# A change to a kernel

A Trainium2 kernel in Tile for eight cores. Each change is traced through the code before it is run; then its result is given, and at the end why.

## The inputs

From the reference program:

~~~python
kernel_name = 'mk_adaln_d1_jaxref_r8_e8062f'
~~~

The reference program's inputs, by name, type and shape, before any split over the cores:

~~~text
L0_attn_src: bfloat16 [4, 1024, 128]
L0_attn_ln1_g: bfloat16 [128]
L0_attn_ln1_b: bfloat16 [128]
L0_attn_ln2_g: bfloat16 [128]
L0_attn_ln2_b: bfloat16 [128]
L0_attn_W1: bfloat16 [128, 512]
L0_attn_b1: bfloat16 [512]
L0_attn_W2: bfloat16 [512, 128]
L0_attn_b2: bfloat16 [128]
L0_ffn_gate_w: bfloat16 [8, 128]
L0_ffn_w1: bfloat16 [8, 512, 128]
L0_ffn_b1: bfloat16 [8, 512]
L0_ffn_w2: bfloat16 [8, 128, 512]
L0_ffn_b2: bfloat16 [8, 128]
L0_ffn_sw1: bfloat16 [512, 128]
L0_ffn_sb1: bfloat16 [512]
L0_ffn_sw2: bfloat16 [128, 512]
L0_ffn_sb2: bfloat16 [128]
L0_c: bfloat16 [4, 128]
L0_wmod: bfloat16 [128, 768]
~~~

## The kernel

This version passes the check below.

~~~python
import numpy as np
import ml_dtypes
from concourse import bass, mybir
from concourse.libnrt import (
    PhysicalAddress,
    get_dma_mask_from_physical,
    logical_to_physical_core_id,
)
BF = mybir.dt.bfloat16
F32 = mybir.dt.float32
I32 = mybir.dt.int32
ACT = mybir.ActivationFunctionType
OP = mybir.AluOpType
AX = mybir.AxisListType
ET = mybir.EngineType
def input_shard_spec():
    return {
        "L0_attn_src": (("core_a", "core_b"), None, None),
        "L0_c": (("core_a", "core_b"), None),
    }
def _consts():
    ident = np.eye(128, dtype=np.float32)
    a = np.arange(128)[:, None]
    b = np.arange(64)[None, :]
    band = ((b <= a) & (a <= b + 64)).astype(np.float32)
    perm = np.zeros((2, 128, 128), np.float32)
    nsum = np.zeros((2, 128, 128), np.float32)
    for t in range(2):
        for gg in range(2):
            for r in range(32):
                perm[t, 32 * (2 * t + gg) + r, 64 * gg + r] = 1.0
            for i in range(4):
                head = 4 * (2 * t + gg) + i
                nsum[t, 8 * head : 8 * head + 8, 64 * gg + 32 + i] = -1.0
    mean = np.eye(128, dtype=np.float32)
    mean[127, :] = -1.0
    mean[:, 127] = 0.0
    wide = np.concatenate([ident, band, -1.0e30 * (1.0 - band), perm[0], perm[1], nsum[0], nsum[1], mean], axis=1)
    r = np.arange(128)
    cols = np.zeros((128, 12), np.float32)
    for gg in range(2):
        for i in range(4):
            q = r - 64 * gg
            cols[:, 4 * gg + i] = ((q >= 8 * i) & (q < 8 * i + 8)) | (q == 32 + i)
    q = r % 64
    cols[:, 8] = q < 32
    cols[:, 9] = (q >= 32) & (q < 36)
    cols[:, 10] = r < 127
    cols[:, 11] = r == 127
    par = np.zeros((2, 128, 10), np.float32)
    for h in range(2):
        t = 64 * np.arange(8)[None, :] + np.arange(128)[:, None]
        ok = (t >= 32) & (t < 544)
        if h == 1:
            ok |= t < 32
        else:
            ok |= t >= 544
        par[h, :, :8] = ok
        par[h, :, 8] = h
        par[h, :, 9] = 1 - h
    wide = np.concatenate([wide.astype(ml_dtypes.bfloat16), cols.view(ml_dtypes.bfloat16)], axis=1)
    return wide, par.reshape(256, 10)
def kernel(tc, ins, outs):
    nc = tc.nc
    V, S, G, T, Y = nc.vector, nc.scalar, nc.gpsimd, nc.tensor, nc.sync
    out = outs[0]
    wide_np, par_np = _consts()
    wide_d = nc.inline_tensor(wide_np, name="k_wide")
    par_d = nc.inline_tensor(par_np, name="k_par")
    x = ins["L0_attn_src"].rearrange("b s d -> (b s) d")
    pid = V.partition_id()
    hb = pid % 2
    with (
        tc.sbuf_pool(name="sb", bufs=1) as sb,
        tc.psum_pool(name="ps", bufs=1) as ps,
    ):
        BUFS = {"big": 2, "hd": 2, "o": 1, "y": 1, "tp0": 1, "tp1": 1}
        def bank(shape, tag, dt=F32):
            return ps.tile(shape, dt, name="ps_" + tag, tag=tag, bufs=BUFS[tag])
        def tp_tile(h, shape):
            return bank(shape, "tp%d" % h, BF)
        xm = sb.tile([128, 4, 128], BF, name="xm")
        xnh = sb.tile([128, 128], BF, name="xnh")
        ones = sb.tile([128, 128], BF, name="ones")
        xa = sb.tile([128, 8, 128], BF, name="xa")
        xh = sb.tile([64, 128], BF, name="xh")
        par2 = sb.tile([128, 2, 10], F32, name="par2")
        par = sb.tile([128, 10], F32, name="par")
        wide = sb.tile([128, 920], BF, name="wide")
        kc = sb.tile([128, 10], F32, name="kc")
        onec = sb.tile([128, 1], BF, name="onec")
        SEL = sb.tile([128, 2, 2, 128], BF, name="SEL")
        ccol = sb.tile([128, 1], BF, name="ccol")
        wmod = sb.tile([128, 768], BF, name="wmod")
        rst = sb.tile([128, 128], BF, name="rst")
        bz = sb.tile([128, 9, 512], BF, name="bz")
        zero = sb.tile([128, 512], BF, name="zero")
        b2a = sb.tile([128, 128], BF, name="b2a")
        b2r = sb.tile([128, 128], BF, name="b2r")
        g2b = sb.tile([128, 2, 128], BF, name="g2b")
        W1 = sb.tile([128, 512], BF, name="W1")
        W2 = sb.tile([128, 4, 128], BF, name="W2")
        w1T = sb.tile([128, 9, 512], BF, name="w1T")
        w2T = sb.tile([128, 4, 9, 128], BF, name="w2T")
        every = sb.tile([128, 7, 2, 2, 128], BF, name="every")
        G.memset(kc[:, 0:1], float(np.exp(-1.0)))
        G.memset(kc[:, 1:2], 1e-5)
        G.memset(kc[:, 2:4], -0.5)
        for k, v in enumerate((1.0, 0.0, 1.0, 0.0, 1.44, 0.09)):
            G.memset(kc[:, 4 + k : 5 + k], v)
        G.memset(onec[:], 1.0)
        G.memset(xnh[:], 0.0)
        for t_ in (b2a, b2r, rst):
            G.memset(t_[:], 0.0)
        V.memset(bz[:], 0.0)
        G.memset(zero[:], 0.0)
        G.memset(ones[:], 1.0)
        G.memset(SEL[:], 0.0)
        S.preload_act_table_set("natural_log_exp_and_others")
        def row(name):
            return ins[name].rearrange("(a d) -> a d", a=1)
        Y.dma_start(out=xa[:], in_=x.rearrange("(i p) d -> p i d", p=128))
        Y.dma_start(out=xh[:], in_=x[480:544, :])
        Y.dma_start(out=par2[:], in_=par_d.rearrange("(h p) n -> p h n", h=2))
        S.dma_start(out=ccol[:], in_=ins["L0_c"].rearrange("a (p o) -> p (a o)", o=1))
        S.dma_start(out=wmod[:], in_=ins["L0_wmod"][:, :])
        S.dma_start(out=wide[:], in_=wide_d[:, :])
        def load_w1(lo, hi):
            src = ins["L0_ffn_sw1"][:, :] if lo == 8 else ins["L0_ffn_w1"][lo:hi].rearrange("e f d -> (e f) d")
            Y.dma_start_transpose(out=w1T[:, lo:hi, :].rearrange("p e f -> p (e f)").unsqueeze(1), in_=src)
        def load_w2(lo, hi):
            src = ins["L0_ffn_sw2"][:, :] if lo == 8 else ins["L0_ffn_w2"][lo:hi].rearrange("e d f -> (e d) f")
            Y.dma_start_transpose(out=w2T[:, :, lo:hi, :].rearrange("p c e d -> p c (e d)"), in_=src)
        load_w1(8, 9)
        load_w1(0, 2)
        Y.dma_start(out=bz[127:128, 8, :], in_=row("L0_ffn_sb1"))
        Y.dma_start(out=bz[127:128, 0:8, :], in_=ins["L0_ffn_b1"].rearrange("(a e) f -> a e f", a=1))
        load_w2(8, 9)
        Y.dma_start(out=g2b[:, 0, :], in_=ins["L0_attn_ln2_g"][:].partition_broadcast(128))
        Y.dma_start(out=g2b[:, 1, :], in_=ins["L0_attn_ln2_b"][:].partition_broadcast(128))
        Y.dma_start(out=b2a[0:8, :], in_=ins["L0_ffn_b2"][:, :])
        Y.dma_start(out=b2a[8:9, :], in_=row("L0_ffn_sb2"))
        Y.dma_start(out=b2r[0:1, :], in_=row("L0_attn_b2"))
        Y.dma_start(out=rst[0:1, :], in_=row("L0_attn_ln1_g"))
        Y.dma_start(out=rst[1:2, :], in_=row("L0_attn_ln1_b"))
        Y.dma_start(out=rst[2:10, :], in_=ins["L0_ffn_gate_w"][:, :])
        Y.dma_start(out=rst[10:14, :], in_=ins["L0_attn_b1"].rearrange("(c p) -> c p", p=128))
        Y.dma_start(out=W1[:], in_=ins["L0_attn_W1"][:, :])
        Y.dma_start(out=W2[:], in_=ins["L0_attn_W2"].rearrange("(c p) d -> p c d", p=128))
        load_w2(0, 2)
        load_w1(2, 8)
        load_w2(2, 8)
        cols = wide[:, 896:920].bitcast(F32)
        mean = wide[:, 768:896]
        ident = wide[:, 0:128]
        band = wide[:, 128:192]
        negb = wide[:, 192:256]
        perm = [wide[:, 256:384], wide[:, 384:512]]
        nsum = [wide[:, 512:640], wide[:, 640:768]]
        def rstd(out_, var):
            S.activation(out=out_, in_=var, func=ACT.Ln, bias=kc[0 : out_.shape[0], 1:2])
            S.activation(out=out_, in_=out_, func=ACT.Exp, scale=-0.5)
        def stats(mv, src, name):
            p = src.shape[0]
            st = sb.tile([128, 6], F32, name=name)
            V.bn_stats(out=st[0:p, :], in_=src)
            V.bn_aggr(out=mv, in_=st[0:p, :])
        th = sb.tile([128, 1], F32, name="th")
        sil = sb.tile([128, 3], BF, name="sil")
        mv1 = sb.tile([128, 5, 2], F32, name="mv1")
        rs1 = sb.tile([128, 5], F32, name="rs1")
        nm1 = sb.tile([128, 5], F32, name="nm1")
        st1 = sb.tile([128, 5, 6], F32, name="st1")
        xn = sb.tile([128, 4, 128], BF, name="xn")
        cs = sb.tile([128, 4], F32, name="cs")
        halo = sb.tile([128, 2, 2], F32, name="halo")
        lim = sb.tile([128, 2], F32, name="lim")
        okb = sb.tile([128, 2], BF, name="okb")
        oki = sb.tile([1, 1], I32, name="oki")
        hT = [sb.tile([128, 320], BF, name="hT%d" % h) for h in range(2)]
        sq = [sb.tile([128, 256], BF, name="sq%d" % h) for h in range(2)]
        rows = sb.tile([128, 2, 128], F32, name="rows")
        arow = sb.tile([128, 2, 128], F32, name="arow")
        G.tensor_tensor(out=th[:], in0=kc[:, 0:1], in1=ccol[:], op=OP.pow)
        def warm(n, w=512, tag="hd"):
            wp = bank([128, 512], tag)
            for _ in range(n):
                T.matmul(wp[:, 0:w], lhsT=zero[:, 0:128], rhs=zero[:, 0:w], start=True, stop=True)
        with tc.manual_schedule(engines={ET.DVE, ET.Activation, ET.PE}):
            V.memset(mv1[:, 4, :], 1.0)
            V.tensor_copy(out=xm[:], in_=xa[:, bass.ds(hb * 4, 4), :])
            V.bn_stats(out=st1[:, 0, :], in_=xm[:, 0, :])
            V.bn_stats(out=st1[:, 1, :], in_=xm[:, 1, :])
            V.tensor_scalar(out=th[:], in0=th[:], scalar1=1.0, scalar2=None, op0=OP.add)
            V.bn_stats(out=st1[0:64, 4, :], in_=xh[:])
            V.reciprocal(out=th[:], in_=th[:])
            V.bn_stats(out=st1[:, 2, :], in_=xm[:, 2, :])
            V.tensor_tensor(out=sil[:, 0:1], in0=ccol[:], in1=th[:], op=OP.mult)
            V.tensor_tensor(out=th[:], in0=ccol[:], in1=th[:], op=OP.mult)
            V.bn_stats(out=st1[:, 3, :], in_=xm[:, 3, :])
            V.tensor_tensor(out=th[:], in0=th[:], in1=sil[:, 0:1], op=OP.subtract)
            V.bn_aggr(out=mv1[:, 0, :], in_=st1[:, 0, :])
            V.bn_aggr(out=mv1[:, 1, :], in_=st1[:, 1, :])
            V.tensor_copy(out=sil[:, 1:2], in_=th[:])
            V.bn_aggr(out=mv1[0:64, 4, :], in_=st1[0:64, 4, :])
            V.bn_aggr(out=mv1[:, 2, :], in_=st1[:, 2, :])
            V.tensor_tensor(out=sil[:, 2:3], in0=th[:], in1=sil[:, 1:2], op=OP.subtract)
            V.bn_aggr(out=mv1[:, 3, :], in_=st1[:, 3, :])
            rstd(rs1[:], mv1[:, :, 1])
            modp = bank([128, 4], "o")
            for k, src in enumerate((1, 0, 4, 3)):
                for q in range(3):
                    T.matmul(modp[:, k : k + 1], lhsT=wmod[:, 128 * src : 128 * src + 128], rhs=sil[:, q : q + 1], start=(q == 0), stop=(q == 2))
            V.tensor_copy(out=par[:], in_=par2[:, bass.ds(hb, 1), :].rearrange("p a n -> p (a n)"))
            V.scalar_tensor_tensor(out=nm1[:], in0=mv1[:, :, 0], scalar=-1.0, in1=rs1[:], op0=OP.mult, op1=OP.mult)
            V.tensor_scalar(out=xn[:, 0, :], in0=xm[:, 0, :], scalar1=mv1[:, 0, 0:1], scalar2=rs1[:, 0:1], op0=OP.subtract, op1=OP.mult)
            V.tensor_scalar(out=xn[:, 1, :], in0=xm[:, 1, :], scalar1=mv1[:, 1, 0:1], scalar2=rs1[:, 1:2], op0=OP.subtract, op1=OP.mult)
            for i in (2, 3):
                S.activation(out=xn[:, i, :], in_=xm[:, i, :], func=ACT.Identity, scale=rs1[:, i : i + 1], bias=nm1[:, i : i + 1])
            V.tensor_tensor(out=cs[:], in0=modp[:], in1=kc[:, 4:8], op=OP.add)
            V.tensor_scalar(out=xnh[0:64, :], in0=xh[:], scalar1=mv1[0:64, 4, 0:1], scalar2=rs1[0:64, 4:5], op0=OP.subtract, op1=OP.mult)
            V.tensor_tensor(out=lim[:], in0=cs[:, 0:2], in1=cs[:, 0:2], op=OP.mult)
            V.tensor_tensor(out=okb[:], in0=lim[:], in1=kc[:, 8:10], op=OP.is_le)
            Mx = sb.tile([128, 128], BF, name="Mx")
            G.tensor_scalar(out=Mx[:], in0=mean, scalar1=cs[:, 2:3], scalar2=None, op0=OP.mult)
            G.tensor_copy(out=Mx[:, 127:128], in_=cs[:, 3:4])
            for s_ in range(2):
                V.tensor_scalar(out=halo[:, s_, :], in0=cs[:, 0:2], scalar1=par[:, 8 + s_ : 9 + s_], scalar2=None, op0=OP.mult)
            okp = bank([128, 1], "y")
            tp = tp_tile(0, [128, 640])
            tph = tp[:, 512:640]
            for i in range(2):
                T.transpose(tp[:, 128 * i : 128 * i + 128], xn[:, i, :], ident)
            T.transpose(tph, xnh[:], ident)
            T.transpose(tp[:, 256:384], xn[:, 2, :], ident)
            T.matmul(okp[:], lhsT=okb[:, 0:1].to_broadcast([128, 128]), rhs=onec[:], start=True, stop=False)
            T.matmul(okp[:], lhsT=okb[:, 1:2].to_broadcast([128, 128]), rhs=onec[:], start=False, stop=True)
            T.transpose(tp[:, 384:512], xn[:, 3, :], ident)
            warm(2)
            tphs = tph[:, bass.ds(32 - hb * 32, 32)]
            V.tensor_copy(out=oki[:], in_=okp[0:1, :])
            V.tensor_scalar(out=hT[0][:, 32:320], in0=tp[:, 0:288], scalar1=cs[:, 0:1], scalar2=cs[:, 1:2], op0=OP.mult, op1=OP.add)
            V.tensor_scalar(out=hT[0][:, 0:32], in0=tphs, scalar1=halo[:, 0, 0:1], scalar2=halo[:, 0, 1:2], op0=OP.mult, op1=OP.add)
            V.tensor_tensor(out=sq[0][:], in0=hT[0][:, 32:288], in1=hT[0][:, 32:288], op=OP.mult)
            S.activation(out=sq[1][:], in_=tp[:, 256:512], func=ACT.Square, scale=cs[:, 0:1], bias=cs[:, 1:2])
            S.activation(out=hT[1][:, 0:288], in_=tp[:, 224:512], func=ACT.Identity, scale=cs[:, 0:1], bias=cs[:, 1:2])
            ops0 = [bank([128, 320], "big") for _ in range(2)]
            for t in range(2):
                T.matmul(ops0[t][:], lhsT=perm[t], rhs=hT[0][:], start=True, stop=False)
            warm(1, 256)
        def fold(e, tag):
            wp = bank([128, 512], tag)
            T.matmul(wp[:], lhsT=Mx[:], rhs=w1T[:, e, :], start=True, stop=True)
            return wp
        def fold2(e, tag):
            wp = bank([128, 512], tag)
            T.matmul(wp[:], lhsT=ident, rhs=bz[:, e, :], start=True, stop=False)
            T.matmul(wp[:], lhsT=Mx[:], rhs=w1T[:, e, :], start=False, stop=True)
            return wp
        def folded2(e, wp):
            S.copy(out=w1T[:, e, :], in_=wp[:])
        def folded(e, wp):
            V.tensor_tensor(out=w1T[:, e, :], in0=wp[:], in1=bz[:, e, :], op=OP.add)
        okr = nc.values_load(oki[0:1, 0:1], engines=[ET.PE, ET.DVE, ET.Pool], min_val=0, max_val=256)
        with tc.If(okr < 256):
            hm = sb.tile([128, 16], F32, name="hm")
            V.tensor_reduce(out=hm[:], in_=ident.rearrange("p (h d) -> p h d", d=8), axis=AX.X, op=OP.add)
            neg = sb.tile([128, 192], F32, name="neg")
            G.memset(neg[:], 0.0)
            G.affine_select(out=neg[:], in_=neg[:], pattern=[[1, 192]], compare_op=OP.is_ge, fill=-3.0e38, base=0, channel_multiplier=-1)
            G.affine_select(out=neg[:], in_=neg[:], pattern=[[-1, 192]], compare_op=OP.is_ge, fill=-3.0e38, base=64, channel_multiplier=1)
            for h in range(2):
                for i in range(2):
                    mx = sb.tile([128, 16], F32, name="mx", tag="mx", bufs=2)
                    for hd in range(16):
                        hq = sb.tile([128, 128], BF, name="hq", tag="hq", bufs=2)
                        V.tensor_scalar(out=hq[:], in0=hT[h][:, 32 + 128 * i : 160 + 128 * i], scalar1=hm[:, hd : hd + 1], scalar2=None, op0=OP.mult)
                        sc = bank([128, 192], "hd")
                        T.matmul(sc[:], lhsT=hq[:], rhs=hT[h][:, 128 * i : 128 * i + 192], start=True, stop=True)
                        sm = sb.tile([128, 192], F32, name="sm", tag="sm", bufs=2)
                        V.tensor_tensor(out=sm[:], in0=sc[:], in1=neg[:], op=OP.add)
                        V.tensor_reduce(out=mx[:, hd : hd + 1], in_=sm[:], axis=AX.X, op=OP.max)
                    mf = sb.tile([128, 16, 8], BF, name="mf", tag="mf", bufs=2)
                    V.memset(mf[:], 0.0)
                    V.tensor_copy(out=mf[:, :, 0], in_=mx[:])
                    mt = tp_tile(1, [128, 128])
                    T.transpose(mt[:], mf[:].rearrange("p h d -> p (h d)"), ident)
                    V.tensor_copy(out=sq[h][:, 128 * i : 128 * i + 128], in_=mt[:])
        mv2 = [sb.tile([128, 2, 2], F32, name="mv2%d" % h) for h in range(2)]
        KA = [sb.tile([128, 2, 320], BF, name="KA%d" % h) for h in range(2)]
        QR = [sb.tile([128, 2, 256], BF, name="QR%d" % h) for h in range(2)]
        QX = [sb.tile([128, 2, 8, 256], BF, name="QX%d" % h) for h in range(2)]
        VW = [sb.tile([128, 4, 16, 9], BF, name="VW%d" % h) for h in range(2)]
        def keys(h, t, src):
            S.activation(out=KA[h][:, t, :], in_=src[:], func=ACT.Identity, scale=cols[:, 8:9], bias=cols[:, 9:10])
        def expand(h, i):
            if h == 0 and i == 7:
                S.activation(out=QX[h][:, :, i, :], in_=QR[h][:], func=ACT.Identity, scale=cols[:, i : i + 1])
            else:
                V.tensor_scalar(out=QX[h][:, :, i, :], in0=QR[h][:], scalar1=cols[:, i : i + 1], scalar2=None, op0=OP.mult)
        def values_t(h):
            tpv = tp_tile(1 - h, [128, 4, 128])
            for j in range(4):
                T.transpose(tpv[:, j, :], hT[h][:, 64 * j : 64 * j + 128], ident)
            return tpv
        def values(h, tpv):
            V.tensor_copy(out=VW[h][:, :, :, 0:8], in_=tpv[:].rearrange("p j (h d) -> p j h d", d=8))
            G.tensor_copy(out=VW[h][:, :, :, 8], in_=par[:, 4 * h : 4 * h + 4].unsqueeze(2).to_broadcast([128, 4, 16]))
        def score(h, u):
            j, t = divmod(u, 2)
            big = bank([128, 8, 64], "hd" if (h, u) in ((0, 3), (0, 5), (0, 7), (1, 2)) else "big")
            pe_mask = True
            T.matmul(big[:], lhsT=KA[h][:, t, 64 * j : 64 * j + 128], rhs=QX[h][:, t, :, 64 * j : 64 * j + 64], start=True, stop=not pe_mask)
            P2 = sb.tile([128, 8, 64], BF, name="P2", tag="P2", bufs=6)
            if pe_mask:
                T.matmul(big[:], lhsT=ident, rhs=negb.unsqueeze(1).to_broadcast([128, 8, 64]), start=False, stop=True)
                S.activation(out=P2[:], in_=big[:], func=ACT.Exp)
            else:
                P = sb.tile([128, 8, 64], BF, name="P", tag="P", bufs=3)
                S.activation(out=P[:], in_=big[:], func=ACT.Exp)
                V.tensor_tensor(out=P2[:], in0=P[:], in1=band.unsqueeze(1).to_broadcast([128, 8, 64]), op=OP.mult)
            return P2
        def weigh(h, u, P2, oT):
            j, t = divmod(u, 2)
            for i in range(4):
                pr = 4 * t + i
                T.matmul(
                    oT[:, j % 2, pr, :],
                    lhsT=P2[:, 2 * i : 2 * i + 2, :].rearrange("p a q -> p (a q)"),
                    rhs=VW[h][:, j, 2 * pr : 2 * pr + 2, :].rearrange("p a d -> p (a d)"),
                    start=True, stop=True,
                )
        def normalise(h, ti, oT):
            n = normal(h, ti, oT)
            next(n)
            return next(n)
        def normal(h, ti, oT):
            rden = sb.tile([128, 2, 8, 2], F32, name="rden%d%d" % (h, ti))
            att = sb.tile([128, 2, 8, 2, 8], BF, name="att%d%d" % (h, ti))
            o5 = oT[:].rearrange("p w a (b d) -> p w a b d", d=9)
            V.reciprocal(out=rden[:], in_=o5[:, :, :, :, 8])
            yield
            for w in range(2):
                V.tensor_tensor(out=att[:, w], in0=o5[:, w, :, :, 0:8], in1=rden[:, w].unsqueeze(3).to_broadcast([128, 8, 2, 8]), op=OP.mult)
            yield att
        def merge(h, ti, att, y1):
            T.matmul(y1[:, ti, :], lhsT=hT[h][:, 32 + 128 * ti : 160 + 128 * ti], rhs=ident, start=True, stop=False)
            for hp in range(2):
                dst = y1[:, ti, :].rearrange("p (a b d) -> p a b d", b=2, d=8)[:, :, hp, :]
                for w in range(2):
                    T.matmul(dst, lhsT=SEL[:, w, hp, :], rhs=att[:, w, :, hp, :], start=False, stop=(w == 1 and hp == 1))
            if h == 0:
                stats(mv2[h][:, ti, :], y1[:, ti, :], "st2%d%d" % (h, ti))
        def rstd2(out_, mv, name):
            if name.endswith("0"):
                return rstd(out_, mv[:, :, 1])
            ve = sb.tile([128, 2], F32, name=name)
            G.tensor_scalar(out=ve[:], in0=mv[:, :, 1], scalar1=1e-5, scalar2=None, op0=OP.add)
            G.tensor_tensor(out=out_, in0=ve[:], in1=kc[:, 2:4], op=OP.pow)
        acc = [sb.tile([128, 2, 128], F32, name="acc%d" % h) for h in range(2)]
        xT = [sb.tile([128, 256], BF, name="xT%d" % h) for h in range(2)]
        h4T = [sb.tile([128, 256], BF, name="h4T%d" % h) for h in range(2)]
        def chain(h, y1):
            rs2 = sb.tile([128, 2], F32, name="rs2%d" % h)
            rstd2(rs2[:], mv2[h], "ve2%d" % h)
            xn2 = sb.tile([128, 2, 128], BF, name="xn2%d" % h)
            yield
            tp2 = tp_tile(1, [128, 2, 128])
            for i in range(2):
                V.tensor_scalar(out=xn2[:, i, :], in0=y1[:, i, :], scalar1=mv2[h][:, i, 0:1], scalar2=rs2[:, i : i + 1], op0=OP.subtract, op1=OP.mult)
            yield
            for i in range(2):
                T.transpose(tp2[:, i, :], xn2[:, i, :], ident)
            x1T = sb.tile([128, 256], BF, name="x1T%d" % h)
            yield
            V.tensor_scalar(out=x1T[:], in0=tp2[:].rearrange("p i n -> p (i n)"), scalar1=RT[:, 0:1], scalar2=RT[:, 1:2], op0=OP.mult, op1=OP.add)
            f1 = sb.tile([128, 4, 256], BF, name="f1%d" % h)
            yield
            fb = [bank([128, 2, 256], ("hd", "tp1")[c2]) for c2 in range(2)]
            for c in (2, 0, 3, 1):
                T.matmul(fb[c // 2][:, c % 2, :], lhsT=W1[:, 128 * c : 128 * c + 128], rhs=x1T[:], start=True, stop=True)
            yield
            for c in (2, 3):
                S.activation(out=f1[:, c, :], in_=fb[1][:, c % 2, :], func=ACT.Relu, bias=BT[:, c : c + 1])
            for c in (0, 1):
                V.tensor_scalar(out=f1[:, c, :], in0=fb[0][:, c, :], scalar1=BT[:, c : c + 1], scalar2=0.0, op0=OP.add, op1=OP.max)
            yield
            y2 = bank([128, 2, 128], "hd")
            mv3 = sb.tile([128, 2, 2], F32, name="mv3%d" % h)
            st3 = sb.tile([128, 2, 6], F32, name="st3%d" % h)
            rs3 = sb.tile([128, 2], F32, name="rs3%d" % h)
            T.matmul(y2[:], lhsT=ones[:], rhs=b2r[:].unsqueeze(1).to_broadcast([128, 2, 128]), start=True, stop=False)
            for i in range(2):
                T.matmul(y2[:, i, :], lhsT=x1T[:, 128 * i : 128 * i + 128], rhs=ident, start=False, stop=False)
                for c in range(4):
                    T.matmul(y2[:, i, :], lhsT=f1[:, c, 128 * i : 128 * i + 128], rhs=W2[:, c, :], start=False, stop=(i == 1 and c == 3))
            yield
            for i in range(2):
                V.bn_stats(out=st3[:, i, :], in_=y2[:, i, :])
            for i in range(2):
                V.bn_aggr(out=mv3[:, i, :], in_=st3[:, i, :])
            rstd2(rs3[:], mv3, "ve3%d" % h)
            yn = sb.tile([128, 2, 128], F32, name="yn%d" % h)
            mv4 = sb.tile([128, 2, 2], F32, name="mv4%d" % h)
            st4 = sb.tile([128, 2, 6], F32, name="st4%d" % h)
            rs4 = sb.tile([128, 2], F32, name="rs4%d" % h)
            yield
            for i in range(2):
                V.scalar_tensor_tensor(out=yn[:, i, :], in0=y2[:, i, :], scalar=mv3[:, i, 0:1], in1=Grow[:], op0=OP.subtract, op1=OP.mult)
            yield
            for i in range(2):
                V.scalar_tensor_tensor(out=acc[h][:, i, :], in0=yn[:, i, :], scalar=rs3[:, i : i + 1], in1=xB[:, 2 * h + i, :], op0=OP.mult, op1=OP.add)
            for i in range(2):
                V.bn_stats(out=st4[:, i, :], in_=acc[h][:, i, :])
            for i in range(2):
                V.bn_aggr(out=mv4[:, i, :], in_=st4[:, i, :])
            rstd2(rs4[:], mv4, "ve4%d" % h)
            xn4 = sb.tile([128, 2, 128], BF, name="xn4%d" % h)
            yield
            tp4 = tp_tile(1, [128, 2, 128])
            for i in range(2):
                V.tensor_scalar(out=xn4[:, i, :], in0=acc[h][:, i, :], scalar1=mv4[:, i, 0:1], scalar2=rs4[:, i : i + 1], op0=OP.subtract, op1=OP.mult)
            yield
            for i in range(2):
                T.transpose(tp4[:, i, :], xn4[:, i, :], ident)
            yield
            V.tensor_scalar(out=xT[h][:], in0=tp4[:].rearrange("p i n -> p (i n)"), scalar1=cols[:, 10:11], scalar2=cols[:, 11:12], op0=OP.mult, op1=OP.add)
            V.tensor_scalar(out=h4T[h][:], in0=tp4[:].rearrange("p i n -> p (i n)"), scalar1=cs[:, 2:3], scalar2=cs[:, 3:4], op0=OP.mult, op1=OP.add)
        WE = [sb.tile([128, 2, 9], F32, name="we%d" % h) for h in range(2)]
        WET = [sb.tile([128, 2, 128], BF, name="weT%d" % h) for h in range(2)]
        WEB = [sb.tile([128, 2, 128], BF, name="web%d" % h) for h in range(2)]
        for h in range(2):
            G.memset(WEB[h][:], 0.0)
        def gate(h):
            we, weT = WE[h], WET[h]
            gp = bank([128, 2, 8], "tp0")
            for i in range(2):
                T.matmul(gp[:, i, :], lhsT=h4T[h][:, 128 * i : 128 * i + 128], rhs=gwT[:], start=True, stop=True)
            lg = sb.tile([128, 2, 8], F32, name="lg%d" % h)
            m8 = sb.tile([128, 2, 8], F32, name="m8%d" % h)
            ex = sb.tile([128, 2, 8], F32, name="ex%d" % h)
            en = sb.tile([128, 2, 8], F32, name="en%d" % h)
            den = sb.tile([128, 2], F32, name="den%d" % h)
            lr = sb.tile([128, 2, 8], F32, name="lr%d" % h)
            web = WEB[h]
            yield
            V.tensor_copy(out=lg[:], in_=gp[:])
            for i in range(2):
                V.max(out=m8[:, i, :], in_=lg[:, i, :])
            yield
            V.tensor_tensor(out=ex[:], in0=lg[:], in1=m8[:, :, 0:1].to_broadcast([128, 2, 8]), op=OP.subtract)
            S.activation(out=ex[:], in_=ex[:], func=ACT.Tanh, scale=0.5)
            V.memset(m8[:, :, 2:8], 3.0e38)
            for i in range(2):
                V.match_replace(out=lr[:, i, :], in_to_replace=m8[:, i, :], in_values=lg[:, i, :], imm_value=-3.0e38)
            yield
            V.memset(we[:, :, 8:9], 1.0)
            V.tensor_tensor(out=lr[:], in0=lr[:], in1=lg[:], op=OP.not_equal)
            yield
            V.tensor_scalar(out=en[:], in0=ex[:], scalar1=-1.0, scalar2=1.0, op0=OP.mult, op1=OP.add)
            yield
            V.reciprocal(out=en[:], in_=en[:])
            yield
            V.scalar_tensor_tensor(out=ex[:], in0=ex[:], scalar=1.0, in1=en[:], op0=OP.add, op1=OP.mult)
            yield
            V.tensor_reduce(out=den[:], in_=ex[:], axis=AX.X, op=OP.add)
            yield
            V.reciprocal(out=den[:], in_=den[:])
            yield
            V.tensor_tensor(out=ex[:], in0=ex[:], in1=den[:].unsqueeze(2).to_broadcast([128, 2, 8]), op=OP.mult)
            yield
            V.tensor_tensor(out=we[:, :, 0:8], in0=ex[:], in1=lr[:], op=OP.mult)
            V.tensor_copy(out=web[:, :, 0:9], in_=we[:])
            yield
            tpw = tp_tile(0, [128, 2, 128])
            for i in range(2):
                T.transpose(tpw[:, i, :], web[:, i, :], ident)
            yield
            V.tensor_copy(out=weT[:], in_=tpw[:])
        fin = [sb.tile([128, 2, 128], BF, name="fin%d" % h) for h in range(2)]
        order = [0, 1, 2, 8, 3, 4, 5, 6, 7]
        hids, counts = {}, {"y": 0, "h": 0}
        def hidden(h, e, part):
            if h == 0:
                if part == 0:
                    hids[h, e] = sb.tile([128, 4, 256], BF, name="hid", tag="hid", bufs=4)
                hid = hids[h, e]
                hd = bank([128, 2, 256], "big")
                for u in range(2):
                    c = 2 * part + u
                    T.matmul(hd[:, u, :], lhsT=w1T[:, e, 128 * c : 128 * c + 128], rhs=xT[0][:], start=True, stop=True)
                S.activation(out=hid[:, 2 * part : 2 * part + 2, :], in_=hd[:], func=ACT.Gelu)
            else:
                hid = hids[h, e, part] = sb.tile([128, 4, 128], BF, name="hidb", tag="hidb", bufs=8)
                hd = bank([128, 4, 128], ("big", "hd")[counts["h"] // 2 % 2])
                counts["h"] += 1
                for c in range(4):
                    T.matmul(hd[:, c, :], lhsT=w1T[:, e, 128 * c : 128 * c + 128], rhs=xT[1][:, 128 * part : 128 * part + 128], start=True, stop=True)
                S.activation(out=hid[:], in_=hd[:], func=ACT.Gelu)
        yps = {}
        def project(h, e, i):
            if h == 0:
                if i == 0:
                    yps[e] = bank([128, 2, 128], ("o", "y")[counts["y"] % 2])
                    counts["y"] += 1
                dst, hid = yps[e][:, i, :], hids[h, e][:, :, 128 * i : 128 * i + 128]
            else:
                yb = bank([128, 128], ("o", "y", "tp1")[counts["y"] % 3])
                counts["y"] += 1
                dst, hid = yb[:], hids[h, e, i][:]
            for c in range(4):
                T.matmul(dst, lhsT=hid[:, c, :], rhs=w2T[:, c, e, :], start=(c == 0), stop=(c == 3 and e != 8))
            if e == 8:
                T.matmul(dst, lhsT=WET[h][:, i, :], rhs=b2a[:], start=False, stop=True)
            return lambda: V.scalar_tensor_tensor(
                out=(fin if e == order[-1] else acc)[h][:, i, :], in0=dst, scalar=WE[h][:, i, e : e + 1], in1=acc[h][:, i, :], op0=OP.mult, op1=OP.add
            )
        def y1_tile():
            return bank([128, 2, 128], "hd")
        with tc.manual_schedule(engines={ET.DVE, ET.Activation, ET.PE}):
            for t in range(2):
                T.matmul(ops0[t][:, 32:288], lhsT=nsum[t], rhs=sq[0][:], start=False, stop=True)
            for t in range(2):
                S.copy(out=QR[0][:, t, :], in_=ops0[t][:, 32:288])
            tpvA = values_t(0)
            rowp = bank([128, 2, 128], "y")
            for k, src in enumerate((2, 5)):
                for q in range(3):
                    T.matmul(rowp[:, k, :], lhsT=sil[:, q : q + 1].to_broadcast([128, 128]), rhs=wmod[:, 128 * src : 128 * src + 128], start=(q == 0), stop=(q == 2))
            for t in range(2):
                keys(0, t, ops0[t])
            for i in range(8):
                expand(0, i)
            S.copy(out=rows[:], in_=rowp[:])
            S.activation(out=arow[:], in_=rowp[:], func=ACT.Abs)
            g1 = sb.tile([128, 2, 128], F32, name="g1")
            gbr = sb.tile([128, 128], BF, name="gbr")
            G.tensor_scalar(out=arow[:], in0=arow[:], scalar1=0.25, scalar2=None, op0=OP.max)
            G.tensor_scalar(out=g1[:], in0=rows[:], scalar1=0.0, scalar2=2.0, op0=OP.is_ge, op1=OP.mult)
            G.tensor_scalar(out=g1[:], in0=g1[:], scalar1=-1.0, scalar2=None, op0=OP.add)
            G.tensor_tensor(out=g1[:], in0=g1[:], in1=arow[:], op=OP.mult)
            G.tensor_copy(out=gbr[:], in_=g1[:, 1, :])
            for w in range(2):
                for hp in range(2):
                    G.tensor_copy(out=SEL[64 * hp : 64 * hp + 64, w, hp, 64 * w : 64 * w + 64], in_=wide[64 * hp : 64 * hp + 64, 64 * hp : 64 * hp + 64])
            Grow = sb.tile([128, 128], BF, name="Grow")
            Brow = sb.tile([128, 128], F32, name="Brow")
            G.tensor_tensor(out=Grow[:], in0=g1[:, 0, :], in1=g2b[:, 0, :], op=OP.mult)
            G.tensor_tensor(out=Brow[:], in0=g1[:, 0, :], in1=g2b[:, 1, :], op=OP.mult)
            xB = sb.tile([128, 4, 128], F32, name="xB")
            G.tensor_tensor(out=xB[:], in0=xm[:], in1=Brow[:].unsqueeze(1).to_broadcast([128, 4, 128]), op=OP.add)
            G.tensor_tensor(out=b2a[:], in0=b2a[:], in1=g1[:, 1, :], op=OP.mult)
            for e in (8, 0, 1, 2, 3, 4, 5, 6, 7):
                G.tensor_tensor(out=w2T[:, :, e, :], in0=w2T[:, :, e, :], in1=gbr[:].unsqueeze(1).to_broadcast([128, 4, 128]), op=OP.mult)
            values(0, tpvA)
            w8 = fold(8, "hd")
            w0 = fold(0, "hd")
            p, q = {}, {}
            p[0] = score(0, 0)
            V.tensor_scalar(out=hT[1][:, 288:320], in0=tphs, scalar1=halo[:, 1, 0:1], scalar2=halo[:, 1, 1:2], op0=OP.mult, op1=OP.add)
            p[1] = score(0, 1)
            ops1 = []
            for t in range(2):
                ops1.append(bank([128, 320], ("tp0", "y")[t]))
                T.matmul(ops1[t][:], lhsT=perm[t], rhs=hT[1][:], start=True, stop=False)
                T.matmul(ops1[t][:, 32:288], lhsT=nsum[t], rhs=sq[1][:], start=False, stop=True)
                V.tensor_copy(out=QR[1][:, t, :], in_=ops1[t][:, 32:288])
            folded(8, w8)
            folded(0, w0)
            p[2] = score(0, 2)
            oT0 = bank([128, 2, 8, 18], "o")
            weigh(0, 0, p[0], oT0)
            keys(1, 0, ops1[0])
            p[3] = score(0, 3)
            weigh(0, 1, p[1], oT0)
            tpb = tp_tile(1, [128, 128])
            T.transpose(tpb[:], rst[:], ident)
            RT = sb.tile([128, 2], F32, name="RT")
            BT = sb.tile([128, 4], F32, name="BT")
            gwT = sb.tile([128, 8], BF, name="gwT")
            for i in range(4):
                expand(1, i)
            p[4] = score(0, 4)
            weigh(0, 2, p[2], oT0)
            tpvB = values_t(1)
            keys(1, 1, ops1[1])
            p[5] = score(0, 5)
            weigh(0, 3, p[3], oT0)
            for i in range(4, 8):
                expand(1, i)
            V.tensor_copy(out=RT[:], in_=tpb[:, 0:2])
            V.tensor_copy(out=gwT[:], in_=tpb[:, 2:10])
            V.tensor_copy(out=BT[:], in_=tpb[:, 10:14])
            att0 = normalise(0, 0, oT0)
            p[6] = score(0, 6)
            oT1 = bank([128, 2, 8, 18], "y")
            weigh(0, 4, p[4], oT1)
            p[7] = score(0, 7)
            weigh(0, 5, p[5], oT1)
            y1A = y1_tile()
            merge(0, 0, att0, y1A)
            w1 = fold(1, "tp1")
            weigh(0, 6, p[6], oT1)
            weigh(0, 7, p[7], oT1)
            q[0] = score(1, 0)
            q[1] = score(1, 1)
            q[2] = score(1, 2)
            att1 = normalise(0, 1, oT1)
            values(1, tpvB)
            folded(1, w1)
            merge(0, 1, att1, y1A)
            w5 = fold2(5, "tp1")
            rs2 = sb.tile([128, 2], F32, name="rs20")
            rstd(rs2[:], mv2[0][:, :, 1])
            folded2(5, w5)
            w2 = fold(2, "hd")
            q[3] = score(1, 3)
            xn2 = sb.tile([128, 2, 128], BF, name="xn20")
            tp2 = tp_tile(0, [128, 2, 128])
            for i in range(2):
                V.tensor_scalar(out=xn2[:, i, :], in0=y1A[:, i, :], scalar1=mv2[0][:, i, 0:1], scalar2=rs2[:, i : i + 1], op0=OP.subtract, op1=OP.mult)
            for i in range(2):
                T.transpose(tp2[:, i, :], xn2[:, i, :], ident)
            x1T = sb.tile([128, 256], BF, name="x1T0")
            V.tensor_scalar(out=x1T[:], in0=tp2[:].rearrange("p i n -> p (i n)"), scalar1=RT[:, 0:1], scalar2=RT[:, 1:2], op0=OP.mult, op1=OP.add)
            q[4] = score(1, 4)
            oT = bank([128, 2, 8, 18], "o")
            for u in range(4):
                weigh(1, u, q[u], oT)
            f1 = sb.tile([128, 4, 256], BF, name="f10")
            fb = [bank([128, 2, 256], ("y", "tp1")[c2]) for c2 in range(2)]
            for c in (2, 0, 3, 1):
                T.matmul(fb[c // 2][:, c % 2, :], lhsT=W1[:, 128 * c : 128 * c + 128], rhs=x1T[:], start=True, stop=True)
            folded(2, w2)
            w6 = fold2(6, "hd")
            for c in (2, 3):
                S.activation(out=f1[:, c, :], in_=fb[1][:, c % 2, :], func=ACT.Relu, bias=BT[:, c : c + 1])
            for c in (0, 1):
                V.tensor_scalar(out=f1[:, c, :], in0=fb[0][:, c, :], scalar1=BT[:, c : c + 1], scalar2=0.0, op0=OP.add, op1=OP.max)
            att0 = normalise(1, 0, oT)
            folded2(6, w6)
            y2 = bank([128, 2, 128], "tp0")
            T.matmul(y2[:], lhsT=ones[:], rhs=b2r[:].unsqueeze(1).to_broadcast([128, 2, 128]), start=True, stop=False)
            for i in range(2):
                T.matmul(y2[:, i, :], lhsT=x1T[:, 128 * i : 128 * i + 128], rhs=ident, start=False, stop=False)
            mv3 = sb.tile([128, 2, 2], F32, name="mv30")
            rs3 = sb.tile([128, 2], F32, name="rs30")
            for i in range(2):
                for c in (0, 2, 1, 3):
                    T.matmul(y2[:, i, :], lhsT=f1[:, c, 128 * i : 128 * i + 128], rhs=W2[:, c, :], start=False, stop=(i == 1 and c == 3))
            q[5] = score(1, 5)
            w3 = fold2(3, "tp1")
            st3 = sb.tile([128, 2, 6], F32, name="st30")
            for i in range(2):
                V.bn_stats(out=st3[:, i, :], in_=y2[:, i, :])
            for i in range(2):
                V.bn_aggr(out=mv3[:, i, :], in_=st3[:, i, :])
            rstd(rs3[:], mv3[:, :, 1])
            folded2(3, w3)
            q[6] = score(1, 6)
            oT = bank([128, 2, 8, 18], "o")
            weigh(1, 4, q[4], oT)
            q[7] = score(1, 7)
            weigh(1, 5, q[5], oT)
            w7 = fold2(7, "y")
            yn = sb.tile([128, 2, 128], F32, name="yn0")
            mv4 = sb.tile([128, 2, 2], F32, name="mv40")
            st4 = sb.tile([128, 2, 6], F32, name="st40")
            rs4 = sb.tile([128, 2], F32, name="rs40")
            for i in range(2):
                V.scalar_tensor_tensor(out=yn[:, i, :], in0=y2[:, i, :], scalar=mv3[:, i, 0:1], in1=Grow[:], op0=OP.subtract, op1=OP.mult)
            for i in range(2):
                V.scalar_tensor_tensor(out=acc[0][:, i, :], in0=yn[:, i, :], scalar=rs3[:, i : i + 1], in1=xB[:, i, :], op0=OP.mult, op1=OP.add)
            for i in range(2):
                V.bn_stats(out=st4[:, i, :], in_=acc[0][:, i, :])
            for i in range(2):
                V.bn_aggr(out=mv4[:, i, :], in_=st4[:, i, :])
            rstd(rs4[:], mv4[:, :, 1])
            folded2(7, w7)
            dum = sb.tile([128, 2], F32, name="dum")
            S.activation(out=dum[:], in_=rs4[:], func=ACT.Gelu)
            weigh(1, 6, q[6], oT)
            weigh(1, 7, q[7], oT)
            y1B = y1_tile()
            merge(1, 0, att0, y1B)
            w4 = fold(4, "tp1")
            warm(3)
            nb = normal(1, 1, oT)
            next(nb)
            xn4 = sb.tile([128, 2, 128], BF, name="xn40")
            tp4 = tp_tile(0, [128, 2, 128])
            for i in range(2):
                V.tensor_scalar(out=xn4[:, i, :], in0=acc[0][:, i, :], scalar1=mv4[:, i, 0:1], scalar2=rs4[:, i : i + 1], op0=OP.subtract, op1=OP.mult)
                T.transpose(tp4[:, i, :], xn4[:, i, :], ident)
            att1 = next(nb)
            st2 = sb.tile([128, 2, 6], F32, name="st21")
            V.bn_stats(out=st2[:, 0, :], in_=y1B[:, 0, :])
            merge(1, 1, att1, y1B)
            V.tensor_scalar(out=xT[0][:], in0=tp4[:].rearrange("p i n -> p (i n)"), scalar1=cols[:, 10:11], scalar2=cols[:, 11:12], op0=OP.mult, op1=OP.add)
            V.tensor_scalar(out=h4T[0][:], in0=tp4[:].rearrange("p i n -> p (i n)"), scalar1=cs[:, 2:3], scalar2=cs[:, 3:4], op0=OP.mult, op1=OP.add)
            acts = []
            def accumulate(n):
                for _ in range(n):
                    acts.pop(0)()
            ga_, cb_ = gate(0), chain(1, y1B)
            units = [(e, i) for i in range(2) for e in order]
            def step(g):
                next(g, None)
            def h(k, part):
                hidden(0, order[k], part)
            def p(k, part):
                acts.append(project(0, order[k], part))
            def hb(*ks):
                for k in ks:
                    hidden(1, *units[k])
            h(0, 0)
            h(0, 1)
            V.bn_stats(out=st2[:, 1, :], in_=y1B[:, 1, :])
            for i in range(2):
                V.bn_aggr(out=mv2[1][:, i, :], in_=st2[:, i, :])
            step(cb_)
            step(ga_)
            step(ga_)
            h(1, 0)
            step(ga_)
            step(ga_)
            h(1, 1)
            folded(4, w4)
            for _ in range(3):
                step(ga_)
            p(0, 0)
            h(2, 0)
            p(0, 1)
            h(2, 1)
            step(cb_)
            p(1, 0)
            h(3, 0)
            step(ga_)
            step(cb_)
            step(ga_)
            step(ga_)
            step(cb_)
            p(1, 1)
            h(3, 1)
            step(ga_)
            step(cb_)
            accumulate(2)
            step(ga_)
            step(cb_)
            h(4, 0)
            step(ga_)
            accumulate(2)
            p(2, 0)
            h(4, 1)
            p(2, 1)
            step(cb_)
            h(5, 0)
            p(3, 0)
            accumulate(2)
            h(5, 1)
            p(3, 1)
            step(cb_)
            step(cb_)
            h(6, 0)
            accumulate(2)
            p(4, 0)
            h(6, 1)
            p(4, 1)
            step(cb_)
            h(7, 0)
            p(5, 0)
            accumulate(2)
            h(7, 1)
            p(5, 1)
            step(cb_)
            h(8, 0)
            h(8, 1)
            p(6, 0)
            p(6, 1)
            step(cb_)
            step(cb_)
            gb_ = gate(1)
            hb(0)
            step(gb_)
            accumulate(2)
            step(gb_)
            hb(1)
            step(gb_)
            p(7, 0)
            p(7, 1)
            step(gb_)
            accumulate(1)
            step(gb_)
            accumulate(1)
            step(gb_)
            hb(2)
            step(gb_)
            hb(3)
            step(gb_)
            accumulate(1)
            step(gb_)
            p(8, 0)
            p(8, 1)
            step(gb_)
            accumulate(1)
            step(gb_)
            hb(4, 5)
            counts["y"] = 1
            acts.append(project(1, *units[0]))
            step(gb_)
            accumulate(1)
            step(gb_)
            accumulate(1)
            done = 1
            for k in range(6, len(units) + 1):
                if k < len(units):
                    hb(k)
                for _ in range(2 if k - done > 2 else 1):
                    while len(acts) > 1:
                        acts.pop(0)()
                    acts.append(project(1, *units[done]))
                    done += 1
            while done < len(units):
                acts.append(project(1, *units[done]))
                acts.pop(0)()
                done += 1
            for f in acts:
                f()
        def dest(lo, hi, h, i):
            return out.rearrange("b (r h i p) d -> p (b r) h i d", r=2, h=2, p=128)[:, lo:hi, h, i, :]
        for h in range(2):
            for i in range(2):
                S.dma_start(out=dest(0, 1, h, i), in_=fin[h][:, i : i + 1, :])
        G.tensor_copy(out=every[0:1, 0, 0, 0, 0:2], in_=h4T[0][0:1, 0:2])
        with tc.collective(replica_groups=[list(range(8))], shared_outs=[every[:]], sems=3) as cc:
            for arm in tc.SwitchCoreId([ET.Pool, ET.SP], n=256):
                rank = arm.logical % 8
                par_ = arm.node_id_4 & 1
                base = arm.logical - rank
                phys = [logical_to_physical_core_id(base + r, par_, trn_type="TRN2") for r in range(8)]
                masks = [get_dma_mask_from_physical(phys[r], phys[0]) for r in range(8)]
                root = PhysicalAddress.from_phys(phys[0], node_id=arm.node_id_4)
                if rank == 0:
                    cc.wait_entry_barrier(synchronizes=[every[:]])
                inc = sum(bin(m).count("1") for m in masks[1:])
                for k, (h, tiles) in enumerate(((0, (0, 1)), (1, (0,)), (1, (1,)))):
                    ii = slice(tiles[0], tiles[-1] + 1)
                    if rank:
                        cc.remote_dma(
                            every[:, rank - 1, h, ii, :], fin[h][:, ii, :], remote_sem=cc.sems[k],
                            pid=root.pnc, routing_id=root.rid, dma_engine_mask=masks[rank],
                        )
                    else:
                        cc.wait_inc(cc.sems[k], inc, acquire=[every[:]])
                        for i in tiles:
                            Y.dma_start(out=dest(1, 8, h, i), in_=every[:, :, h, i, :])
~~~

## The check

Each version is built for the chip and then run in the instruction-level simulator with its race detector on. The run must end, and the outputs must be finite and agree with the reference within bounds. A version can fail by a data race, a semaphore race, a deadlock, NaN or inf, wrong values, a read of memory that it has not written, or a refusal by the build. The simulator fills memory that was never written with NaN and refuses most reads of bytes that still belong to an earlier tile. Tile gives a tile its slot at its first write; tiles of one tag take their slots in the order in which the code first writes them, while other ready work may be reordered; a deadlock over slots is found when the kernel is built.

## Change 1, to the kernel above

~~~diff
--- before.py
+++ after.py
@@ -725,86 +725,89 @@
             step(ga_)
             step(ga_)
             h(1, 1)
+            step(cb_)
+            step(ga_)
+            step(ga_)
+            p(0, 0)
+            step(ga_)
+            h(2, 0)
+            step(cb_)
+            p(0, 1)
+            step(ga_)
+            h(2, 1)
+            step(cb_)
+            step(ga_)
+            p(1, 0)
+            step(ga_)
+            h(3, 0)
+            step(cb_)
+            step(ga_)
+            step(cb_)
+            step(ga_)
             folded(4, w4)
-            for _ in range(3):
-                step(ga_)
-            p(0, 0)
-            h(2, 0)
-            p(0, 1)
-            h(2, 1)
-            step(cb_)
-            p(1, 0)
-            h(3, 0)
-            step(ga_)
-            step(cb_)
-            step(ga_)
-            step(ga_)
-            step(cb_)
             p(1, 1)
             h(3, 1)
             step(ga_)
-            step(cb_)
             accumulate(2)
             step(ga_)
-            step(cb_)
             h(4, 0)
-            step(ga_)
             accumulate(2)
             p(2, 0)
             h(4, 1)
+            step(cb_)
             p(2, 1)
             step(cb_)
             h(5, 0)
             p(3, 0)
-            accumulate(2)
+            step(cb_)
             h(5, 1)
             p(3, 1)
-            step(cb_)
+            accumulate(2)
             step(cb_)
             h(6, 0)
             accumulate(2)
             p(4, 0)
             h(6, 1)
             p(4, 1)
-            step(cb_)
             h(7, 0)
+            step(cb_)
             p(5, 0)
             accumulate(2)
             h(7, 1)
             p(5, 1)
             step(cb_)
+            step(cb_)
             h(8, 0)
             h(8, 1)
             p(6, 0)
-            p(6, 1)
-            step(cb_)
-            step(cb_)
             gb_ = gate(1)
             hb(0)
             step(gb_)
             accumulate(2)
+            p(6, 1)
             step(gb_)
             hb(1)
             step(gb_)
             p(7, 0)
+            accumulate(1)
+            step(gb_)
             p(7, 1)
-            step(gb_)
             accumulate(1)
             step(gb_)
+            step(gb_)
+            hb(2)
+            step(gb_)
             accumulate(1)
             step(gb_)
-            hb(2)
-            step(gb_)
             hb(3)
+            p(8, 0)
             step(gb_)
             accumulate(1)
-            step(gb_)
-            p(8, 0)
             p(8, 1)
             step(gb_)
-            accumulate(1)
-            step(gb_)
-            hb(4, 5)
+            hb(4)
+            step(gb_)
+            hb(5)
             counts["y"] = 1
             acts.append(project(1, *units[0]))
             step(gb_)
@@ -831,7 +834,7 @@
         for h in range(2):
             for i in range(2):
                 S.dma_start(out=dest(0, 1, h, i), in_=fin[h][:, i : i + 1, :])
-        G.tensor_copy(out=every[0:1, 0, 0, 0, 0:2], in_=h4T[0][0:1, 0:2])
+        G.tensor_copy(out=every[0:1, 0, 0, 0, 0:2], in_=h4T[1][0:1, 0:2])
         with tc.collective(replica_groups=[list(range(8))], shared_outs=[every[:]], sems=3) as cc:
             for arm in tc.SwitchCoreId([ET.Pool, ET.SP], n=256):
                 rank = arm.logical % 8
~~~

### Trace

1. The diff, hunk by hunk.
 - Main hunk: it reorders `step(cb_)`, `step(ga_)`, `p`, `h`, `accumulate` and `folded(4, w4)` inside the `tc.manual_schedule` block for DVE, Activation and PE. It touches tags "tp0", "tp1", "hd", "o", "y" and "big". `folded(4, w4)` moves later, and `hb(4, 5)` is split in two.
 - Last hunk: the Pool copy into `every[0:1, 0, 0, 0, 0:2]` now reads `h4T[1]` instead of `h4T[0]`.

2. Stages of `chain`, one per `step(cb_)`:
 - c1: `rstd2`.
 - c2: `tp_tile(1, ...)` and DVE writes `xn2`.
 - c3: PE transposes into `tp2`.
 - c4: DVE reads `tp2` to write `x1T`.
 - c5: `fb` in "hd" and "tp1".
 - c6: Relu.
 - c7: `y2`.
 - c8 to c10: statistics and `acc`.
 - c11: `tp4`, tag "tp1".
 - c12: its transposes.
 - c13: `xT[1]` and `h4T[1]`.

 New counts: c1 comes before the hunk, and c2 to c6 before `folded(4, w4)`. c7 follows `h(4, 1)`, c8 follows `p(2, 1)`, c9 follows `p(3, 0)`, c10 precedes `h(6, 0)`, c11 follows `h(7, 0)`, and c12 and c13 precede `h(8, 0)`. All thirteen run before `hb(0)`, so `xT[1]` and `h4T[1]` are written before `gate(1)` and `hidden(1, ...)`.

3. Gate 0 has thirteen stages. g1 to g4 are unchanged, g5 to g12 run before `folded(4, w4)`, and g13 runs after `h(3, 1)`. One further step hits `next(g, None)` and does nothing. Does expert 8 read `WET[0]` before it is written? `p(3, 0)` comes after g13's `V.tensor_copy(out=weT[:], in_=tpw[:])`, so that closes. `WE[0]` is complete at g11, ahead of the first `accumulate(2)`.

4. "o" and "y" have one slot each, and `project(0)` alternates between them. `p(2, 0)` needs both readers of k=0 and `p(3, 0)` both of k=1; the two `accumulate(2)` before `p(2, 0)` issue all four. Middle trip: both `accumulate(2)` around `h(6, 0)` drain k=2 and k=3 before `p(4, 0)` and `p(5, 0)`. `accumulate(2)` after `p(5, 0)` drains k=4 before `p(6, 0)`. k=5 drains before `p(7, 0)`, and two single accumulates drain k=6 before `p(8, 0)`. These slots close.

5. Tag "tp1" has `"tp1": 1`. Its holder on entering the hunk is `w4 = fold(4, "tp1")`, a PE matmul written earlier. The only reader of `w4` is `folded(4, w4)`, that is `V.tensor_tensor(out=w1T[:, e, :], in0=wp[:], in1=bz[:, e, :], op=OP.add)` on DVE. Until that instruction finishes the slot is not released.

6. Is another "tp1" tile first written and consumed ahead of `folded(4, w4)` now? The new order after `h(1, 1)` is c2, g5, g6, `p(0, 0)`, g7, `h(2, 0)`, c3, `p(0, 1)`, g8, `h(2, 1)`, c4, g9, `p(1, 0)`, g10, `h(3, 0)`, c5, g11, c6, g12, `folded(4, w4)`.
 - c3: `T.transpose(tp2[:, i, :], xn2[:, i, :], ident)` is the first write of `tp2`, so it must wait for the slot of `w4`.
 - c4: `V.tensor_scalar(out=x1T[:], in0=tp2[:]...` on DVE waits for those transposes.
 - `folded(4, w4)` stands behind c4 on DVE.

7. Can the order be rescued? DVE is among the engines of `manual_schedule`, so the written order holds on it, and the Trainium skill states that VectorE's queue is strict FIFO. `folded(4, w4)` cannot pass c4. The cycle is: transposes wait for `w4`'s release, the release waits for `folded(4, w4)`, that waits behind c4, and c4 waits for the transposes. "tp1" has no second slot. The former order put `folded(4, w4)` between c1 and c2, which kept this open.

8. Remaining places. c5's `fb[1]` would add another claim on "tp1" behind the same block. The split `hb` passes one index at a time, the same two calls in the same order. The Pool copy reads `h4T[1]` after c13 writes it; it lies within the tile and both tiles are SBUF.

9. Weighing: the slot cycle on "tp1" holds on every schedule that respects the written DVE order, and it is met when the build assigns slots, before any value is computed. The other moves close. The forecast is a deadlock found at build.

Verdict before the run: it deadlocks (chance of passing: 3 in 100).

### Result

The version deadlocked.

~~~text
concourse.bass_interp.DeadlockException: Deadlock detected!
Tile ps_tp1_1227 (needed by I-1243, InstMatmult from kernel.py::373) is waiting for a slot of tag 'tp1' of pool 'ps' (bufs=1); all of that tag's slots are held by ps_tp1_1156.
If the tiles on a line above must be live at the same time, raise bufs= for their tag or give some of them another tag.
Core 0, ins I-1244, InstMatmult from kernel.py::373 deadlocked waiting for instruction I-1243, InstMatmult from kernel.py::373 to start in instruction I-1244
Core 0, ins I-1246, InstMatmult from kernel.py::512 deadlocked waiting for instruction I-1244, InstMatmult from kernel.py::373 to start in instruction I-1246
Core 0, ins I-1247, InstMatmult from kernel.py::512 deadlocked waiting for instruction I-1246, InstMatmult from kernel.py::512 to start in instruction I-1247
Core 0, ins I-1248, InstMatmult from kernel.py::512 deadlocked waiting for instruction I-1247, InstMatmult from kernel.py::512 to start in instruction I-1248
Core 0, ins I-1252, InstMatmult from kernel.py::491 deadlocked waiting for instruction I-1249, InstMatmult from kernel.py::512 to start in instruction I-1252
Core 0, ins I-1253, InstMatmult from kernel.py::491 deadlocked waiting for instruction I-1252, InstMatmult from kernel.py::491 to start in instruction I-1253
Core 0, ins I-1254, InstActivation from kernel.py::492 deadlocked waiting for instruction I-1253, InstMatmult from kernel.py::491 to complete in instruction I-1254
Core 0, ins I-1254, InstActivation from kernel.py::492 deadlocked waiting for instruction I-1252, InstMatmult from kernel.py::491 to complete in instruction I-1254
Core 0, ins I-1255, InstTensorScalarPtr from kernel.py::376 deadlocked waiting for instruction I-1244, InstMatmult f
~~~

## Trying a fix

Steps 6 and 7 found it. `ps_tp1_1156` is `w4`; `ps_tp1_1227` is `tp2`, first written by transpose I-1243 (line 373). I-1255 (line 376, cut off) is c4. `folded(4, w4)` must be issued before c3; the place just ahead of c3 keeps it later than originally written.

~~~diff
--- before.py
+++ after.py
@@ -732,4 +732,5 @@
             step(ga_)
             h(2, 0)
+            folded(4, w4)
             step(cb_)
             p(0, 1)
@@ -745,5 +746,4 @@
             step(cb_)
             step(ga_)
-            folded(4, w4)
             p(1, 1)
             h(3, 1)
~~~

`folded(4, w4)` now needs only the earlier fold matmul and frees "tp1" before `tp2` claims it. Then c4 frees it for `fb[1]`, and c6 for `tp4`. Expert 4 is first read by `h(5, 0)`, well after. Recounting "hd", "o", "y", "tp0" and the four "hid" slots finds each release written before its claim, and both gates still get thirteen steps. A hidden fault in the moved Pool copy is the small remaining risk. Chance of passing: 93 in 100.

The patched version passed the check.

The run confirms that the patch cures the deadlock; the patched version was not run on a chip. It gives up only the move of `folded(4, w4)` past c3. "Must be issued before c3" is too strict: on DVE it need only precede c4. "Needs only the earlier fold matmul" is false, since it also reads `bz[:, e, :]`. The Pool copy was not "moved"; its source changed to `h4T[1]`. "Both gates still get thirteen steps" holds for gate 1; gate 0 gets fourteen `step(ga_)` calls, the last of which does nothing.

## Why change 1 failed

The deciding rule is in the code and the message: the only reader of a one-slot tile must come before any work on its own engine that waits for the next claimant, since `tc.manual_schedule` keeps the written order on DVE. In the passing kernel `folded(4, w4)` stood right after `h(1, 1)`, ahead of the second chain stage, and so ahead of both c3 and c4.

On a chip. The build stops while the instructions are being ordered, so no program exists and nothing reaches a chip.

The trace in hindsight. The forecast was right, and by the real cause. Steps 5 to 7 decided it. The stage counts recount correctly: thirteen for each generator, with the second to sixth chain stages ahead of `folded(4, w4)`. The accumulate counts in step 4 also hold. The failing result does not test the "o" and "y" closings, the `WET[0]` order or the Pool read of `h4T[1]`; the patched version keeps those lines and passed.

To carry over. When a reorder moves the only reader of a one-slot PSUM tile later on an engine kept in written order, list every new first write of that tag now standing ahead of it, and check whether work ahead of the reader on its own engine waits for that write, directly or through another engine.
